# A change to a kernel

A Trainium2 kernel in raw Bass. Each change is traced through the code before it is run; then its result is given, and at the end why.

## The inputs

From the reference program:

~~~python
kernel_name = 'mk_flamingo_gated_d2_seqx_r8_74b1d4'
~~~

The reference program's inputs, by name, type and shape:

~~~text
x: float32 [4, 256, 256]
itok_BxS_13_99985: int32 [4, 256]
ctx_2048: float32 [4, 256, 256]
g_xattn: float32 [2]
g_ffn: float32 [2]
L0_ffn_w_gate: float32 [1024, 256]
L0_ffn_w_up: float32 [1024, 256]
L0_ffn_w_down: float32 [256, 1024]
L1_xattn_Wq: float32 [256, 2048]
L1_xattn_Wk: float32 [256, 2048]
L1_xattn_Wv: float32 [256, 2048]
L1_xattn_Wo: float32 [2048, 256]
L1_ffn_gate_w: float32 [32, 256]
L1_ffn_gate_bias: float32 [32]
L1_ffn_fc1_w: float32 [128, 256]
L1_ffn_fc2_w: float32 [256, 128]
L1_ffn_w1: float32 [32, 128, 128]
L1_ffn_w2: float32 [32, 128, 128]
L1_ffn_shared_up_w: float32 [512, 256]
L1_ffn_shared_down_w: float32 [256, 512]
~~~

## The kernel

This version passes the check below. Parts that the changes do not touch are left out, as marked.

~~~python
import concourse.bass as bass
from concourse import mybir
from contextlib import ExitStack
def flamingo_two_layer_kernel(nc, x, ids, ctx_t, g_xattn, g_ffn, w_gate_t, w_up_t, w_down_t,
                              w_blocks, w_tail, gate_w_t, gate_bias, fc1_t, fc2_t, ident_in, had_in, cw_scratch, k_scratch, v_scratch, out, batches):
    F32, F32R, BF16, I32 = mybir.dt.float32, mybir.dt.float32r, mybir.dt.bfloat16, mybir.dt.int32
    ALU, ACT, AX = mybir.AluOpType, mybir.ActivationFunctionType, mybir.AxisListType
    P = 128
    T, D = x.shape
    NB = batches
    S = T // NB
    NT = T // P
    DC = D // P
    NG = 2
    GN = NT // NG
    GT = T // NG
    GB = NB // NG
    INTER = w_gate_t.shape[1]
    IC = INTER // P
# ... lines 20 to 30 left out
    ROUND = 12582912.0
    RSQRT_GUESS = float(0x5F3759DF - 2**31)
    QK_SCALE = float(P) ** -0.5
    W_COUNT = float(INTER * D)
    CW_LEAST = 1e-30
    ctx = ExitStack()
    with ctx:
        def sb(name, shape, dt=F32, where=None):
            return (where or ctx).enter_context(nc.sbuf_tensor(name, shape, dt))
        def sem(name):
            return ctx.enter_context(nc.semaphore(name))
# ... lines 42 to 45 left out
        eye = sb("eye", [P, P])
        ident = eye[:, :]
# ... lines 48 to 67 left out
        before = sb("before", [P, NGRP, NGRP])
        cwT = [sb(f"cwT{g}", [P, P]) for g in range(NG)]
        early = ExitStack()
        cT_hi = sb("cT_hi", [P, DC, NB * S], F32R, early)
        cT_lo = sb("cT_lo", [P, DC, NB * S], F32R, early)
        kv_w_hi = [sb(f"kv_w_hi{i}", [P, 4 * D], F32R, early) for i in range(2)]
        kv_w_lo = [sb(f"kv_w_lo{i}", [P, 4 * D], F32R, early) for i in range(2)]
        kv_out = [sb(f"kv_out{i}", [P, 512], F32R, early) for i in range(4)]
        blk_raw = [sb(f"blk_raw{i}", [P, 4 * D], F32, early) for i in range(2)]
        wq_hi, wq_lo, wo_hi, wo_lo = [None] * 4, [None] * 4, [None] * 4, [None] * 4
        def head_weights(q, where):
            wq_hi[q] = sb(f"wq_hi{q}", [P, 4 * D], F32R, where)
            wq_lo[q] = sb(f"wq_lo{q}", [P, 4 * D], F32R, where)
            wo_hi[q] = sb(f"wo_hi{q}", [P, 4 * D], F32R, where)
            wo_lo[q] = sb(f"wo_lo{q}", [P, 4 * D], F32R, where)
        head_weights(1, early)
        region = ExitStack()
        cT_raw = sb("cT_raw", [P, DC, NB * S], F32, region)
        ids_row = sb("ids_row", [P, T], I32, region)
        ge_row = sb("ge_row", [P, NB - 1, T], I32, region)
        wraw = [sb(f"wraw{i}", [P, 2 * INTER], F32, region) for i in range(3)]
        wq8 = [sb(f"wq8_{i}", [P, 2 * INTER], BF16, region) for i in range(3)]
        ids_col = sb("ids_col", [P, NT], I32, region)
        ge_col = sb("ge_col", [P, NB - 1, NT], F32, region)
        tgm = sb("tgm", [P, NB, NT], F32, region)
        had_raw = sb("had_raw", [P, 4, P], F32, region)
        had = sb("had", [P, 2, 2 * P], F32R, region)
        wsum = sb("wsum", [P, 3], F32, region)
        wmean = sb("wmean", [P, 3], F32, region)
        wscale = sb("wscale", [P, 3], F32, region)
        fdown = sb("fdown", [P, 1], F32, region)
        am = sb("am", [P, NT], F32, region)
        am_r = sb("am_r", [P, NT], F32, region)
        am_c = sb("am_c", [P, NT], F32, region)
# ... lines 102 to 107 stand in the diff
        a_sel = sb("a_sel", [P, NG, DC, GT], F32, part)
        z_hi = sb("z_hi", [P, NG, DC, GT], F32R, part)
        z_lo = sb("z_lo", [P, NG, DC, GT], F32R, part)
        a_silu = sb("a_silu", [P, DC, GT], F32, part)
        part.close()
        part = ExitStack()
        inner = sb("inner", [P, 2, INTER], F32, part)
        fly = sb("fly", [P, INTER], F32, part)
# ... lines 116 to 121 stand in the diff
        region = ExitStack()
        head_weights(0, region)
        k_hl = [sb(f"k_hl{i}", [P, 2, GT], F32R, region) for i in range(2)]
        v_hl = [sb(f"v_hl{i}", [P, 2, GN * P], F32R, region) for i in range(2)]
        qT_hi = [sb(f"qT_hi{i}", [P, GT], F32R, region) for i in range(2)]
        qT_lo = [sb(f"qT_lo{i}", [P, GT], F32R, region) for i in range(2)]
        kv_hi = [sb(f"kv_hi{i}", [P, 512], F32R, region) for i in range(4)]
        head_weights(2, region)
        head_weights(3, region)
        probs = sb("probs", [P, GB, 2, S], F32, region)
        pT_hi = sb("pT_hi", [P, GB, 2, S], F32R, region)
        pT_lo = sb("pT_lo", [P, GB, 2, S], F32R, region)
        oT_hi = [sb(f"oT_hi{i}", [P, GT], F32R, region) for i in range(2)]
        oT_lo = [sb(f"oT_lo{i}", [P, GT], F32R, region) for i in range(2)]
        region.close()
        early.close()
        region = ExitStack()
        def keep(*tensors):
            for t in tensors:
                n = 1
                for d in t.shape[1:]:
                    n *= d
                sb("under_" + t.name, [P, n], F32, region)
        s_hi = sb("s_hi", [P, SC, GT], F32R, region)
        s_lo = sb("s_lo", [P, SC, GT], F32R, region)
        keep(*kv_w_hi, *kv_w_lo)
        xl_hi, xl_lo = [None] * NG, [None] * NG
        xl_hi[0] = sb("xl_hi0", [P, GT], F32R, region)
        xl_lo[0] = sb("xl_lo0", [P, GT], F32R, region)
        s_sq = sb("s_sq", [P, 2, GT], F32, region)
        keep(*blk_raw, wq_hi[1], wq_lo[1])
        cw_row = [sb(f"cw_row{i}", [P, GT], F32, region) for i in range(4)]
        keep(wq_hi[0], wq_lo[0])
# ... lines 155 to 181 left out
        ex_hi, ex_lo = [None] * 2, [None] * 2
        ex_hi[0] = sb("ex_hi0", [P, 4 * D], F32R, region)
        ex_lo[0] = sb("ex_lo0", [P, 4 * D], F32R, region)
        for q in (2, 3):
            keep(wq_hi[q], wq_lo[q], wo_hi[q], wo_lo[q])
        xl_hi[1] = sb("xl_hi1", [P, GT], F32R, region)
        xl_lo[1] = sb("xl_lo1", [P, GT], F32R, region)
        ex_hi[1] = sb("ex_hi1", [P, 4 * D], F32R, region)
        ex_lo[1] = sb("ex_lo1", [P, 4 * D], F32R, region)
        e_hi.append(sb("e_hi3", [P, GT], F32R, region))
        e_lo.append(sb("e_lo3", [P, GT], F32R, region))
        region.close()
        ps = ctx.enter_context(nc.psum_tensor("ps", [P, 8, 512], F32))
        ld_const, ld_had, ld_ids, ld_gates = sem("ld_const"), sem("ld_had"), sem("ld_ids"), sem("ld_gates")
        ld_ctx = [sem(f"ld_ctx{g}") for g in range(NG)]
        ld_x = [sem(f"ld_x{g}") for g in range(NG)]
        ld_w = [sem(f"ld_w{i}") for i in range(3)]
        ld_small = sem("ld_small")
        ld_blk = [sem(f"ld_blk{i}") for i in range(2)]
        ld_k = [sem(f"ld_k{i}") for i in range(2)]
        ld_v = [sem(f"ld_v{i}") for i in range(2)]
        kv_stored = [sem(f"kv_stored{i}") for i in range(4)]
        ld_cw = [sem(f"ld_cw{i}") for i in range(4)]
        cw_stored, out_stored = sem("cw_stored"), sem("out_stored")
        dve_step, pool_step = sem("dve_step"), sem("pool_step")
        set_up, h_ready, hT_filled, hT_hi_done, hT_done = (
            sem("set_up"), sem("h_ready"), sem("hT_filled"), sem("hT_hi_done"), sem("hT_done"))
        first_T_filled, first_hi_done, first_T_done = sem("first_T_filled"), sem("first_hi_done"), sem("first_T_done")
        tanh_done, masks_ready = sem("tanh_done"), sem("masks_ready")
        ctx_hi_done, ctx_done = sem("ctx_hi_done"), sem("ctx_done")
        a_filled, a_first_copied, a_taken = sem("a_filled"), sem("a_first_copied"), sem("a_taken")
        a_silu_done, z_ready, z_hi_done, z_done = sem("a_silu_done"), sem("z_ready"), sem("z_hi_done"), sem("z_done")
        y0_filled, y0_taken = sem("y0_filled"), sem("y0_taken")
# ... lines 215 to 221 stand in the diff
        fT_filled, fT_hi_done, fT_done = sem("fT_filled"), sem("fT_hi_done"), sem("fT_done")
        had_filled, s2_ready, q2_done, q2_clipped = sem("had_filled"), sem("s2_ready"), sem("q2_done"), sem("q2_clipped")
        q2T_filled, q2T_done, y1_filled, y1_taken = sem("q2T_filled"), sem("q2T_done"), sem("y1_filled"), sem("y1_taken")
        small_split = sem("small_split")
        blk_hi_done, blk_done, first_keys_done = sem("blk_hi_done"), sem("blk_done"), sem("first_keys_done")
        kv_filled, kv_taken = sem("kv_filled"), sem("kv_taken")
        kv_hi_done, kv_split = sem("kv_hi_done"), sem("kv_split")
        k_hi_done, k_done, v_hi_done, v_done = sem("k_hi_done"), sem("k_done"), sem("v_hi_done"), sem("v_done")
        q_filled, q_hi_done, q_done = sem("q_filled"), sem("q_hi_done"), sem("q_done")
        s_filled, max_done, exp_done, rsum_done, probs_done = (
            sem("s_filled"), sem("max_done"), sem("exp_done"), sem("rsum_done"), sem("probs_done"))
        p_filled, p_hi_done, p_done = sem("p_filled"), sem("p_hi_done"), sem("p_done")
        o_filled, o_hi_done, o_done = sem("o_filled"), sem("o_hi_done"), sem("o_done")
        y2_filled, y2_taken = sem("y2_filled"), sem("y2_taken")
        logit_filled, logit_exp = sem("logit_filled"), sem("logit_exp")
        xl_filled, xl_hi_done, xl_done = sem("xl_filled"), sem("xl_hi_done"), sem("xl_done")
        su_filled, su_relu, su_hi_done, su_taken, s_done = (
            sem("su_filled"), sem("su_relu"), sem("su_hi_done"), sem("su_taken"), sem("s_done"))
        sd_added = sem("sd_added")
        ln_counted, ln_ready = sem("ln_counted"), sem("ln_ready")
        sc_done, sbias_done, gtop_done, masked_done, left_done, wsel_done, wden_done = (
            sem("sc_done"), sem("sbias_done"), sem("gtop_done"), sem("masked_done"), sem("left_done"), sem("wsel_done"), sem("wden_done"))
        cw_ready, cwT_filled, cwT_done = sem("cw_ready"), sem("cwT_filled"), sem("cwT_done")
        up_filled, root_done, e_hi_done, e_sq_done, down_done = (
            sem("up_filled"), sem("root_done"), sem("e_hi_done"), sem("e_sq_done"), sem("down_done"))
        low_by_pool, low_by_dve = sem("low_by_pool"), sem("low_by_dve")
        yl_done, y4_filled, y4_taken = sem("yl_done"), sem("y4_filled"), sem("y4_taken")
        block = ctx.enter_context(nc.Block())
        Q_BANK, S_BANK, P_BANK, O_BANK, Y_BANK = [0, 1], [2, 3], [4, 5], 1, [6, 7]
        Y0_PAIR = [6, 0, 2, 6, 0, 2, 6, 0]
        UP_BANK = [2, 3, 4, 5]
        BLOCKS = [("K", 0), ("V", 0), ("K", 1), ("V", 1), ("K", 2), ("Q", 0), ("K", 3), ("O", 0), ("V", 2), ("Q", 1), ("V", 3),
                  ("O", 1), ("V", 0), ("Q", 2), ("K", 1), ("O", 2), ("V", 1), ("Q", 3), ("K", 2), ("V", 2), ("O", 3),
# ... lines 255 to 346 left out
        def _(sp):
# ... lines 348 to 359 left out
            sp.dma_start(eye[:, :], ident_in).then_inc(ld_const, 16)
# ... lines 361 to 376 left out
            def store(key):
                for k in fills(key):
# ... lines 379 to 381 left out
                    for part, src in ((1, kv_out[k % 4]),) if raw else ((0, kv_hi[k % 4]), (1, kv_out[k % 4])):
                        src = src[:, :].bitcast(F32)
                        if kind == "K":
                            dst = k_scratch[g, 4 * quad + n, :, part, :]
                        else:
                            dst = v_scratch[g, 4 * quad:4 * quad + 4, :, part, n, :].rearrange("h p d -> p h d")
# ... lines 388 to 470 left out
        def _(pool):
# ... lines 472 to 477 left out
            def block_low(j):
                pool.wait_ge(blk_hi_done, j + 1)
                hi, lo = block_parts(j)
                nc.gpsimd.tensor_tensor(lo[:, :], blk_raw[j % 2][:, :], hi[:, :].bitcast(F32), ALU.subtract).then_inc(blk_done, 1)
            def key_low(u):
                if u < NU and is_raw(u, "K"):
                    pool.wait_ge(k_hi_done, raws(u, "K"))
                    k = k_hl[u % 2]
                    nc.gpsimd.tensor_tensor(k[:, 1, :], k[:, 1, :].bitcast(F32), k[:, 0, :].bitcast(F32), ALU.subtract).then_inc(k_done, 1)
            def value_low(u):
                if u < NU and is_raw(u, "V"):
                    pool.wait_ge(v_hi_done, raws(u, "V"))
                    v = v_hl[u % 2]
                    nc.gpsimd.tensor_tensor(v[:, 1, :], v[:, 1, :].bitcast(F32), v[:, 0, :].bitcast(F32), ALU.subtract).then_inc(v_done, 1)
            pool.wait_ge(blk_hi_done, 1)
            for n in range(4):
                s = slice(n * D, (n + 1) * D)
                nc.gpsimd.tensor_tensor(kv_w_lo[0][:, s], blk_raw[0][:, s], kv_w_hi[0][:, s].bitcast(F32), ALU.subtract)\
# ... lines 496 to 500 left out
            for i in range(3):
# ... lines 502 to 504 left out
                own(nc.gpsimd.tensor_scalar(wraw[i][:, :], wraw[i][:, :], wscale[:, i:i + 1], ROUND, ALU.mult, ALU.add))
                own(nc.gpsimd.tensor_scalar(wraw[i][:, :], wraw[i][:, :], ROUND + 1.0, ROUND - 1.0, ALU.min, ALU.max))
                nc.gpsimd.tensor_scalar(wq8[i][:, :], wraw[i][:, :], -ROUND, 1.0, ALU.add, ALU.mult).then_inc(w_ternary, 1)
# ... lines 508 to 515 left out
            nc.gpsimd.tensor_tensor(gw_lo[:, :, :], gw_raw[:, :, :], gw_hi[:, :, :].bitcast(F32), ALU.subtract)
            nc.gpsimd.tensor_tensor(fc1_lo[:, :, :], fc1_raw[:, :, :], fc1_hi[:, :, :].bitcast(F32), ALU.subtract).then_inc(small_split, 1)
# ... lines 518 to 520 left out
            for n in range(NT):
# ... lines 522 to 524 left out
                half = INTER // 2
                src = inner[:, n % 2, :]
                nc.gpsimd.tensor_tensor(fly[:, 0:half], src[:, 0:half], src[:, half:INTER], ALU.add)
                nc.gpsimd.tensor_tensor(fly[:, half:INTER], src[:, 0:half], src[:, half:INTER], ALU.subtract).then_inc(fly_step, 1)
# ... lines 529 to 532 left out
                nc.gpsimd.tensor_tensor(d[:, :, 1], f[:, :, 0], f[:, :, 1], ALU.subtract).then_inc(fly_done, 1)
# ... lines 534 to 551 left out
            def shared_low(n):
                pool.wait_ge(su_taken, n + 1)
                nc.gpsimd.tensor_tensor(s_lo[:, n % SC, :], s_sq[:, n % 2, :], s_hi[:, n % SC, :].bitcast(F32), ALU.subtract)\
# ... lines 555 to 574 left out
            def mask_groups(g):
# ... lines 576 to 579 left out
                own(G.tensor_tensor(cmp[:, :, :, :], other, own_score, ALU.subtract))
# ... lines 581 to 597 left out
            def choose(g):
                pool.wait_ge(left_done, g + 1)
                own(G.tensor_tensor(sel[:, :, :], masked[:, :, :], left[:, :, :], ALU.subtract))
# ... lines 601 to 644 left out
            def expert_low(i):
# ... lines 646 to 652 left out
                nc.gpsimd.tensor_tensor(e_lo[i % 4][:, :], e_sq[i % 2][:, :], e_hi[i % 4][:, :].bitcast(F32), ALU.subtract)\
# ... lines 654 to 679 left out
        def _(act):
            def norm_hi(k, g, bank):
                act.wait_ge(hT_filled, k * NG + g + 1)
                nc.scalar.activation(hT_hi[:, :, g * GT:(g + 1) * GT], ps[:, bank:bank + 2, :], ACT.Copy).then_inc(hT_hi_done, 1)
            def block_high(j):
# ... lines 685 to 691 left out
                elif j >= UNIT_OF_BLOCK[0]:
                    act.wait_ge(y2_filled, 4)
                nc.scalar.activation(block_parts(j)[0][:, :], blk_raw[j % 2][:, :], ACT.Copy).then_inc(blk_hi_done, 1)
            def take(key):
                for k in fills(key):
                    act.wait_ge(kv_filled, k + 1)
                    if k >= 4:
                        act.wait_ge(kv_stored[k % 4], 16 * stores_into(k % 4, k - 1))
                    if k < FRONT_UNITS:
                        nc.scalar.activation(kv_out[k % 4][:, :].bitcast(F32), ps[:, fill_bank(k), :], ACT.Copy).then_inc(kv_taken, 1)
                    else:
                        nc.scalar.activation(kv_hi[k % 4][:, :], ps[:, fill_bank(k), :], ACT.Copy).then_inc(kv_hi_done, 1)
            for g in range(NG):
                s = slice(g * GT, (g + 1) * GT)
                act.wait_ge(ld_ctx[g], 16)
                nc.scalar.activation(cT_hi[:, :, s], cT_raw[:, :, s], ACT.Copy).then_inc(ctx_hi_done, 1)
                if g == 0:
                    block_high(0)
            take("s0")
            for c, (filled, done) in enumerate(((first_T_filled, first_hi_done), (hT_filled, hT_hi_done))):
                act.wait_ge(filled, 1)
                nc.scalar.activation(hT_hi[:, c, 0:GT], ps[:, 6 + c, :], ACT.Copy).then_inc(done, 1)
            take("s1")
            def sum_weight(i):
                act.wait_ge(ld_w[i], 16)
                return nc.scalar.activation(wq8[i][:, :], wraw[i][:, :], ACT.Abs, accum_out=wsum[:, i:i + 1])
            def first_expert(g):
                act.wait_ge(a_filled, NB * g + 1)
                nc.scalar.activation(a_sel[:, g, :, :], ps[:, 2:4, :], ACT.Copy).then_inc(a_first_copied, 1)
            sum_weight(0)
            first_expert(0)
            sum_weight(1)
            act.wait_ge(ld_gates, 32)
# ... lines 725 to 733 stand in the diff
                    take("a11")
                    block_high(1)
                act.wait_ge(a_taken, (NB - 1) * (g + 1))
                nc.scalar.activation(a_silu[:, :, :], a_sel[:, g, :, :], ACT.Silu).then_inc(a_silu_done, 1)
                act.wait_ge(z_ready, g + 1)
                nc.scalar.activation(z_hi[:, g, :, :], a_sel[:, g, :, :], ACT.Copy).then_inc(z_hi_done, 1)
            take("y2")
            take("y6")
            block_high(2)
# ... lines 743 to 749 stand in the diff
                    nc.scalar.activation(k_hl[u % 2][:, 0, :], k_hl[u % 2][:, 1, :].bitcast(F32), ACT.Copy).then_inc(k_hi_done, 1)
            def value_high(u):
                if u < NU and is_raw(u, "V"):
                    act.wait_ge(ld_v[u % 2], 16 * (u // 2 + 1))
                    nc.scalar.activation(v_hl[u % 2][:, 0, :], v_hl[u % 2][:, 1, :].bitcast(F32), ACT.Copy).then_inc(v_hi_done, 1)
            def query_high(u):
                act.wait_ge(q_filled, u + 1)
                nc.scalar.activation(qT_hi[u % 2][:, :], ps[:, Q_BANK[u == 1], :], ACT.Copy, scale=QK_SCALE).then_inc(q_hi_done, 1)
            tokens_back(0)
            for i in range(NT + 3):
                if i < NT:
                    act.wait_ge(gate_filled, i + 1)
                    b = pair_of["G", i]
                    nc.scalar.activation(inner[:, i % 2, :], ps[:, b:b + 2, :], ACT.Silu, scale=c_gate[:, i:i + 1])\
                        .then_inc(silu_done, 1)
                    take("g" + str(i))
                    take("u" + str(i))
                if i < 2:
                    block_high(3 + i)
                if i == GN - 1:
                    tokens_back(1)
# ... lines 771 to 777 stand in the diff
                    nc.scalar.activation(fT_hi[:, :, :], ps[:, b:b + 2, :], ACT.Copy).then_inc(fT_hi_done, 1)
                if i == 1:
# ... lines 780 to 785 stand in the diff
                if i == 2:
                    take("f1")
                    block_high(5)
                elif i == 3:
                    block_high(6)
                elif i == 5:
                    key_high(0)
                elif i == 6:
                    value_high(0)
                elif i == 7:
                    key_high(1)
                    block_high(7)
                elif i == NT:
                    take("d5")
                elif i == NT + 1:
                    take("c6")
                    norm_hi(1, 0, pair_of["N", 0])
                    take("d6")
            query_high(0)
            query_high(1)
            block_high(8)
            block_high(9)
            def exponent(u, b):
                act.wait_ge(max_done, GB * u + b + 1)
                for t in range(2):
                    last = nc.scalar.activation(probs[:, b, t, :], ps[:, S_BANK[b], t * S:(t + 1) * S], ACT.Exp,
                                                bias=nmax[:, b, t:t + 1], accum_out=esum[:, b, t:t + 1])
                last.then_inc(exp_done, 1)
            def probs_high(u, b):
                act.wait_ge(p_filled, GB * u + b + 1)
                nc.scalar.activation(pT_hi[:, b, :, :].rearrange("p k q -> p (k q)"), ps[:, P_BANK[b], :], ACT.Copy).then_inc(p_hi_done, 1)
            def output_high(u):
                act.wait_ge(o_filled, u + 1)
                nc.scalar.activation(oT_hi[u % 2][:, :], ps[:, O_BANK, :], ACT.Copy).then_inc(o_hi_done, 1)
            def norm_chunk_high(g, c, bank, n):
                act.wait_ge(hT_filled, n)
                nc.scalar.activation(hT_hi[:, c, g * GT:(g + 1) * GT], ps[:, bank, :], ACT.Copy).then_inc(hT_hi_done, 1)
# ... lines 823 to 826 left out
            def latent_high(g, bank):
# ... lines 828 to 831 left out
                nc.scalar.activation(xl_hi[g][:, :], ps[:, bank, :], ACT.Copy).then_inc(xl_hi_done, 1)
# ... lines 833 to 838 left out
            def weights_back(g, bank):
                act.wait_ge(cwT_filled, g + 1)
                nc.scalar.activation(cwT[g][:, :], ps[:, bank, 0:P], ACT.Copy).then_inc(cwT_done, 1)
# ... lines 842 to 893 left out
            for i in range(NI):
# ... lines 895 to 899 left out
                if i == E + 1:
                    act.wait_ge(down_done, E)
                    nc.scalar.activation(yl[0][:, :], ps[:, 0, :], ACT.Copy).then_inc(yl_done, 2)
# ... lines 903 to 905 left out
            for half in range(2):
                s = slice(half * 2 * P, (half + 1) * 2 * P)
                nc.scalar.activation(yl[1][:, s], ps[:, 1, s], ACT.Copy).then_inc(yl_done, 1)
        @block.vector
        def _(dve):
# ... lines 911 to 926 left out
            def newton(t0, t1, count):
                v, y, t = ln_v[:, t0:t1], ln_y[:, t0:t1], ln_t[:, t0:t1]
                for _ in range(count):
                    own(V.scalar_tensor_tensor(t, y, 0.5, y, ALU.mult, ALU.mult))
                    own(V.tensor_tensor(t, t, v, ALU.mult))
                    own(V.scalar_tensor_tensor(y, t, 1.5, y, ALU.subtract, ALU.mult))
# ... lines 933 to 935 left out
            def scaled(g):
                for n in range(g * GN, (g + 1) * GN):
                    last = V.tensor_scalar(h[:, n, :], xr[:, n, :], mv[:, n, 0:1], ln_y[:, n:n + 1], ALU.subtract, ALU.mult)
# ... lines 939 to 945 left out
            def norm_lo(k, g, bank):
                dve.wait_ge(hT_hi_done, k * NG + g + 1)
                s = slice(g * GT, (g + 1) * GT)
                V.tensor_tensor(hT_lo[:, :, s], ps[:, bank:bank + 2, :], hT_hi[:, :, s].bitcast(F32), ALU.subtract).then_inc(hT_done, 1)
            def context_low(g):
                s = slice(g * GT, (g + 1) * GT)
                dve.wait_ge(ctx_hi_done, g + 1)
                V.tensor_tensor(cT_lo[:, :, s], cT_raw[:, :, s], cT_hi[:, :, s].bitcast(F32), ALU.subtract).then_inc(ctx_done, 1)
# ... lines 954 to 959 left out
            for c, (hi_done, done) in enumerate(((first_hi_done, first_T_done), (hT_hi_done, hT_done))):
                dve.wait_ge(hi_done, 1)
                V.tensor_tensor(hT_lo[:, c, 0:GT], ps[:, 6 + c, :], hT_hi[:, c, 0:GT].bitcast(F32), ALU.subtract).then_inc(done, 1)
# ... lines 963 to 971 left out
            for e in range(1, NB - 1):
                V.tensor_tensor(tgm[:, e, :], ge_col[:, e - 1, :], ge_col[:, e, :], ALU.subtract)
# ... lines 974 to 981 left out
            for g in range(NG):
# ... lines 983 to 990 left out
                        last = V.copy_predicated(a_sel[:, g, c, :], ge_row[:, e - 1, s], ps[:, b + c, :])
                    last.then_inc(a_taken, 1)
                    if g == 0 and e == 2:
                        norm_lo(0, 1, 6)
                    if g == 0 and e == 3:
                        gates_and_means()
                    dve.wait_ge(a_taken, (NB - 1) * g + e)
                dve.wait_ge(a_silu_done, g + 1)
                V.tensor_tensor(a_sel[:, g, :, :], a_sel[:, g, :, :], a_silu[:, :, :], ALU.mult).then_inc(z_ready, 1)
                dve.wait_ge(z_hi_done, g + 1)
                V.tensor_tensor(z_lo[:, g, :, :], a_sel[:, g, :, :], z_hi[:, g, :, :].bitcast(F32), ALU.subtract).then_inc(z_done, 1)
            def add_experts(tiles, counted=None):
                before = {}
                for e in range(NB):
                    for n in tiles:
                        if e == 0:
                            dve.wait_ge(y0_filled, n + 1)
                        else:
                            dve.wait_ge(dve_step, before[n])
                        ins = V.scalar_tensor_tensor(xr[:, n, :], ps[:, Y0_PAIR[n] + e // 2, (e % 2) * D:(e % 2 + 1) * D],
                                                     tgm[:, e, n:n + 1], xr[:, n, :], ALU.mult, ALU.add)
                        if e < NB - 1:
                            steps[0] += 1
                            before[n] = steps[0]
                            ins.then_inc(dve_step, 1)
                        else:
                            ins.then_inc(y0_taken, 1)
                    if e == 0 and counted is not None:
                        dve.wait_ge(y0_taken, counted + 1)
                        stats(counted)
            def quantise(g):
                s = slice(g * GN, (g + 1) * GN)
                own(V.tensor_reduce(am[:, s], h[:, s, :], AX.X, ALU.max, apply_absolute_value=True))
# ... lines 1024 to 1036 stand in the diff
            def query_low(u):
                dve.wait_ge(q_hi_done, u + 1)
                V.scalar_tensor_tensor(qT_lo[u % 2][:, :], ps[:, Q_BANK[u == 1], :], QK_SCALE, qT_hi[u % 2][:, :].bitcast(F32),
                                       ALU.mult, ALU.subtract).then_inc(q_done, 1)
            def probs_low(u, b):
                dve.wait_ge(p_hi_done, GB * u + b + 1)
                V.tensor_tensor(pT_lo[:, b, :, :].rearrange("p k q -> p (k q)"), ps[:, P_BANK[b], :],
                                pT_hi[:, b, :, :].rearrange("p k q -> p (k q)").bitcast(F32), ALU.subtract).then_inc(p_done, 1)
            def output_low(u):
                dve.wait_ge(o_hi_done, u + 1)
                V.tensor_tensor(oT_lo[u % 2][:, :], ps[:, O_BANK, :], oT_hi[u % 2][:, :].bitcast(F32), ALU.subtract).then_inc(o_done, 1)
            def take_max(u, b):
                dve.wait_ge(s_filled, GB * u + b + 1)
                V.tensor_reduce(nmax[:, b, :], ps[:, S_BANK[b], :].rearrange("p (t k) -> p t k", t=2), AX.X, ALU.max,
                                negate=True).then_inc(max_done, 1)
            def invert_sum(u, b):
                dve.wait_ge(exp_done, GB * u + b + 1)
                V.reciprocal(rsum[:, b, :], esum[:, b, :]).then_inc(rsum_done, 1)
            def add_attention(n):
                dve.wait_ge(y2_filled, n // 2 + 1)
                V.scalar_tensor_tensor(xr[:, n, :], ps[:, Y_BANK[n % GN // 2], (n % 2) * D:(n % 2 + 1) * D], tg[:, 1:2],
                                       xr[:, n, :], ALU.mult, ALU.add).then_inc(y2_taken, 1)
            def count(n):
                dve.wait_ge(y2_taken, n + 1)
                return stats(n)
            def aggregate(g):
                for n in range(g * GN, (g + 1) * GN):
                    last = V.bn_aggr(mv[:, n, :], st[:, n, :])
                last.then_inc(ln_counted, 1)
            def normalise(k, tiles):
                dve.wait_ge(ln_ready, k + tiles[0] // GN)
                for n in tiles:
                    last = V.tensor_scalar(h[:, n, :], xr[:, n, :], mv[:, n, 0:1], ln_y[:, n:n + 1], ALU.subtract, ALU.mult)
                return last
            def fill_low(key):
                for k in fills(key):
                    dve.wait_ge(kv_hi_done, k + 1 - FRONT_UNITS)
                    V.tensor_tensor(kv_out[k % 4][:, :], ps[:, fill_bank(k), :], kv_hi[k % 4][:, :].bitcast(F32),
                                    ALU.subtract).then_inc(kv_split, 1)
            def norm_chunk_low(g, c, bank, n):
                dve.wait_ge(hT_hi_done, n)
                s = slice(g * GT, (g + 1) * GT)
                V.tensor_tensor(hT_lo[:, c, s], ps[:, bank, :], hT_hi[:, c, s].bitcast(F32), ALU.subtract).then_inc(hT_done, 1)
            def latent_low(g, bank):
                dve.wait_ge(xl_hi_done, g + 1)
                V.tensor_tensor(xl_lo[g][:, :], ps[:, bank, :], xl_hi[g][:, :].bitcast(F32), ALU.subtract).then_inc(xl_done, 1)
# ... lines 1083 to 1137 left out
            for i in range(NT + 3):
                if i == NT + 2:
                    query_low(0)
                    query_low(1)
                if i < NT:
                    b = pair_of["U", i]
                    dve.wait_ge(silu_done, i + 1)
                    dve.wait_ge(up_values_filled, i + 1)
                    V.tensor_tensor(inner[:, i % 2, :], inner[:, i % 2, :], ps[:, b:b + 2, :].rearrange("p a n -> p (a n)"),
                                    ALU.mult).then_inc(inner_done, 1)
                if i == 0:
                    quantise(1)
                if 0 <= i - 2 < NT:
                    n = i - 2
                    b, a = pair_of["H", n], am2[:, n % 2, :]
                    dve.wait_ge(had_filled, n + 1)
                    own(V.tensor_reduce(a[:, 0:1], ps[:, b:b + 2, :], AX.XY, ALU.max, apply_absolute_value=True))
                    own(V.tensor_scalar(a[:, 1:2], a[:, 0:1], c_up[:, n:n + 1], Q_EPS, ALU.mult, ALU.max))
                    own(V.reciprocal(a[:, 0:1], a[:, 1:2]))
                    V.tensor_scalar(a[:, 2:3], a[:, 0:1], 128.0, c_up[:, n:n + 1], ALU.mult, ALU.mult).then_inc(s2_ready, 1)
                    V.tensor_scalar(a[:, 3:4], a[:, 1:2], fdown[:, 0:1], None, ALU.mult)
                if i == NT:
                    newton(0, GN, 1)
                if 0 <= i - 1 < NT:
                    n = i - 1
                    b = pair_of["F", n]
                    dve.wait_ge(fT_hi_done, n + 1)
                    V.tensor_tensor(fT_lo[:, :, :].rearrange("p c t -> p (c t)"), ps[:, b:b + 2, :].rearrange("p a n -> p (a n)"),
                                    fT_hi[:, :, :].rearrange("p c t -> p (c t)").bitcast(F32), ALU.subtract).then_inc(fT_done, 1)
                if 0 <= i - 3 < NT:
                    n = i - 3
                    dve.wait_ge(y1_filled, n + 1)
                    dve.wait_ge(dve_step, steps[0])
                    V.scalar_tensor_tensor(xr[:, n, :], ps[:, pair_of["C", n], 0:D], am2[:, n % 2, 3:4], xr[:, n, :],
# ... lines 1172 to 1178 stand in the diff
                if i == NT - 1:
                    factors_begin(0, GN)
                elif i == NT:
                    newton(0, GN, 2)
                    scaled(0).then_inc(h_ready, 1)
                elif i == NT + 1:
                    norm_lo(1, 0, pair_of["N", 0])
                elif i == NT + 2:
                    own(last)
            for u in range(NU + 1):
                if u == 1:
                    fill_low("e0")
                if u < NU:
                    take_max(u, 0)
                if u > 1:
                    fill_low("e" + str(u - 1))
                if u:
                    step_task_low("e" + str(u - 1))
                if u == NH + 2:
                    add_attention(0)
                    add_attention(1)
                if u:
                    probs_low(u - 1, 0)
                if u < NU:
                    take_max(u, 1)
                fill_low("m" + str(u))
                step_task_low("m" + str(u))
                if u == NH + 2:
                    add_attention(2)
                    add_attention(3)
                if u:
                    probs_low(u - 1, 1)
                if u < NU:
# ... lines 1212 to 1251 left out
            def expert_low(i):
# ... lines 1253 to 1257 left out
                V.tensor_tensor(e_lo[i % 4][:, :], ps[:, UP_BANK[i % 4], :], e_hi[i % 4][:, :].bitcast(F32), ALU.subtract)\
# ... lines 1259 to 1310 left out
        def _(pe):
            mm = nc.tensor.matmul
            def product(dst, lhs, rhs, first=True, last=True, check=True):
                (l_hi, l_lo), (r_hi, r_lo) = lhs, rhs
                kw = {} if check else {"skip_group_check": True}
                mm(dst, l_lo, r_hi, start=first, stop=False, **kw)
                mm(dst, l_hi, r_lo, start=False, stop=False, **kw)
                return mm(dst, l_hi, r_hi, start=False, stop=last, **kw)
# ... lines 1319 to 1321 left out
            def transpose_norm(k, g, bank):
                pe.wait_ge(h_ready, k * NG + g + 1)
                for c in range(DC):
                    for j in range(GN):
                        last = nc.tensor.transpose(ps[:, bank + c, j * P:(j + 1) * P], h[:, g * GN + j, c * P:(c + 1) * P], ident)
# ... lines 1327 to 1399 left out
            def probs_back(u, b):
# ... lines 1401 to 1406 left out
                for k in range(2):
                    for t in range(2):
                        last = nc.tensor.transpose(ps[:, P_BANK[b], k * S + t * P:k * S + (t + 1) * P],
                                                   probs[:, b, t, k * P:(k + 1) * P], ident)
# ... lines 1411 to 1438 left out
                at = slice(u % 4 * D, (u % 4 + 1) * D)
                for n in (2 * half, 2 * half + 1):
                    last = product(ps[:, Y_BANK[half], n % 2 * D:(n % 2 + 1) * D],
                                   both(oT_hi[u % 2], oT_lo[u % 2], A, slice(n * P, (n + 1) * P)), both(wo_hi[quad], wo_lo[quad], A, at),
                                   head == 0 and n % 2 == 0, head == NH - 1 and n % 2 == 1, check=False)
                if head == NH - 1:
                    last.then_inc(y2_filled, 1)
            w_gate = wq8[0][:, :].rearrange("p (c n) -> p c n", c=DC)
            w_up = wq8[1][:, :].rearrange("p (c n) -> p c n", c=DC)
            w_down = wq8[2][:, :].rearrange("p (c n) -> p c n", c=IC)
            freed = {"Q": q1T_done, "G": silu_done, "U": inner_done, "C": y1_taken, "H": q2_done, "F": fT_done, "N": hT_done}
            def wait_freed(user):
                done = user[1] + 1
                if user[0] == "N":
                    done += NG
                pe.wait_ge(freed[user[0]], done)
            def fill(u, n):
                if u == "W":
                    fill_units(n)
                    return
                if u == "P":
                    query(n)
                    return
                if u != "D":
                    b, user = pair_of[u, n], user_before[u, n]
                    if user:
                        wait_freed(user)
                    else:
                        if b in Y0_PAIR:
                            pe.wait_ge(y0_taken, NT - Y0_PAIR[::-1].index(b))
                        if b == 0:
                            pe.wait_ge(kv_taken, FILL_AT["f1"][-1] + 1)
                        elif b == 4:
# ... lines 1472 to 1480 stand in the diff
                    pe.wait_ge(scales_ready, n // GN + 1)
                    pe.wait_ge(w_ternary, 1 if u == "G" else 2)
                    w = w_gate if u == "G" else w_up
                    for half in range(2):
                        for d in range(DC):
                            last = mm(ps[:, b + half, :], qT[:, n // GN, d, n % GN * P:(n % GN + 1) * P],
                                      w[:, d, half * 512:(half + 1) * 512], start=(d == 0), stop=(d == DC - 1))
                    last.then_inc(gate_filled if u == "G" else up_values_filled, 1)
                elif u == "F":
                    pe.wait_ge(fly_done, n + 1)
                    for c in range(IC):
                        last = nc.tensor.transpose(ps[:, b + c // 4, (c % 4) * P:(c % 4 + 1) * P], inner[:, n % 2, c * P:(c + 1) * P], ident)
                    last.then_inc(fT_filled, 1)
                elif u == "H":
                    pe.wait_ge(fT_done, n + 1)
                    pe.wait_ge(had_copied, 1)
                    for k in range(IC // 2):
                        dst = ps[:, b + k // 2, (k % 2) * 2 * P:(k % 2 + 1) * 2 * P]
                        for m, part in enumerate((fT_lo, fT_hi)):
                            for a in range(2):
                                last = mm(dst, part[:, 2 * k + a, :], had[:, a, :], start=(m + a == 0), stop=(m + a == 2))
                    last.then_inc(had_filled, 1)
                elif u == "N":
                    transpose_norm(1, n, b)
# ... lines 1505 to 1511 stand in the diff
                    pe.wait_ge(w_ternary, 3)
                    for c in range(IC):
                        last = mm(ps[:, pair_of["C", n], 0:D], q2T[:, c, :], w_down[:, c, :], start=(c == 0), stop=(c == IC - 1))
                    last.then_inc(y1_filled, 1)
            fill_units("s0")
            pe.wait_ge(ld_const, 16)
            transpose_norm(0, 0, 6)
            fill_units("s1")
            for g in range(NG):
                if g:
                    pe.wait_ge(hT_done, 2)
                for e in range(NB):
                    if g == 0 and e % 2 == 0:
                        pe.wait_ge(ctx_done, e // 2 + 1)
                    if e >= 2 or g:
                        before_e = (e - 2) % NB
                        before_g = g if e >= 2 else g - 1
                        if before_e == 0:
                            pe.wait_ge(a_first_copied, before_g + 1)
                        else:
                            pe.wait_ge(a_taken, (NB - 1) * before_g + before_e)
                    for f in range(DC):
                        for c in range(DC):
                            if g == 0 and e == 0 and f == 0:
                                pe.wait_ge(hT_done if c else first_T_done, 1)
                            last = product(ps[:, 2 + 2 * (e % 2) + f, :],
                                           both(cT_hi, cT_lo, A, c, slice(e * S + f * P, e * S + (f + 1) * P)),
                                           both(hT_hi, hT_lo, A, c, slice(g * GT, (g + 1) * GT)), c == 0, c == DC - 1)
                    last.then_inc(a_filled, 1)
                    if g == 0 and e == 2:
                        transpose_norm(0, 1, 6)
                    if g == 0 and e == 3:
                        pe.wait_ge(set_up, 1)
                        pe.wait_ge(wsum_done, 1)
                        pe.wait_ge(hT_done, 2)
                        mm(ps[:, 7, 0:3], ones[:, :], wsum[:, :], start=True, stop=True).then_inc(wtot_filled, 1)
# ... lines 1548 to 1585 left out
            def do_task(g, task, bank):
                kind, n = task
                s = slice(g * GT, (g + 1) * GT)
                if kind in "MN":
                    half = 1 if kind == "M" else g
                    pe.wait_ge(h_ready, 2 * NG if kind == "M" else 2 * NG + g + 1)
                    for j in range(GN):
                        last = nc.tensor.transpose(ps[:, bank, j * P:(j + 1) * P], h[:, half * GN + j, n * P:(n + 1) * P], ident)
# ... lines 1594 to 1614 left out
                else:
                    pe.wait_ge(cw_ready, g + 1)
                    nc.tensor.transpose(ps[:, bank, 0:P], cw[:, :, :].rearrange("p n e -> p (n e)"), ident).then_inc(cwT_filled, 1)
# ... lines 1618 to 1670 left out
            def routed_out(g, n):
# ... lines 1672 to 1674 left out
                last = mm(ps[:, bank, at], yl[g][:, n * P:(n + 1) * P], fc2[:, :], start=False, stop=ends, skip_group_check=True)
# ... lines 1676 to 1717 left out
def kernel(**inputs):
# ... lines 1719 to 1722 left out
    B, S, D = a["x"].shape
    T, P = B * S, 128
# ... lines 1725 to 1735 left out
    arrays = {
# ... lines 1737 to 1753 left out
        "ident": np.eye(P, dtype=np.float32),
# ... lines 1755 to 1767 left out
~~~

## The check

Each version is built for the chip and then run in the instruction-level simulator with its race detector on. The run must end, and the outputs must be finite and agree with the reference within bounds. A version can fail by a data race, a semaphore race, a deadlock, NaN or inf, wrong values, a read of memory that it has not written, or a refusal by the build. The simulator fills memory that was never written with NaN and refuses most reads of bytes that still belong to an earlier tile.

## Change 1, to the kernel above

~~~diff
--- before.py
+++ after.py
@@ -102,6 +102,8 @@
         c_gate = sb("c_gate", [P, NT], F32, region)
         c_up = sb("c_up", [P, NT], F32, region)
         qtok = sb("qtok", [P, GN, D], F32, region)
+        q1 = sb("q1", [P, GN, D], BF16, region)
+        eye_b = sb("eye_b", [P, P], BF16, region)
         qT = sb("qT", [P, NG, DC, GT], BF16, region)
         am2 = sb("am2", [P, 2, 4], F32, region)
         part = ExitStack()
@@ -116,6 +118,7 @@
         fT_hi = sb("fT_hi", [P, IC, P], F32R, part)
         fT_lo = sb("fT_lo", [P, IC, P], F32R, part)
         q2 = sb("q2", [P, INTER], F32, part)
+        q2_b = sb("q2_b", [P, INTER], BF16, part)
         q2T = sb("q2T", [P, IC, P], BF16, part)
         part.close()
         region.close()
@@ -215,7 +218,7 @@
         wsum_done, wtot_filled, wscale_done, w_ternary = (
             sem("wsum_done"), sem("wtot_filled"), sem("wscale_done"), sem("w_ternary"))
         q1_ready, q1T_filled, q1T_done = sem("q1_ready"), sem("q1T_filled"), sem("q1T_done")
-        had_copied = sem("had_copied")
+        had_copied, eye_copied = sem("had_copied"), sem("eye_copied")
         gate_filled, up_values_filled, silu_done, inner_done = sem("gate_filled"), sem("up_values_filled"), sem("silu_done"), sem("inner_done")
         fly_step, fly_done = sem("fly_step"), sem("fly_done")
         scales_ready = sem("scales_ready")
@@ -725,9 +728,11 @@
             nc.scalar.activation(tg[:, :], gl[:, :], ACT.Tanh).then_inc(tanh_done, 1)
             norm_hi(0, 1, 6)
             sum_weight(2).then_inc(wsum_done, 1)
+            act.wait_ge(ld_const, 16)
             act.wait_ge(ld_had, 16)
             nc.scalar.activation(had[:, :, :].rearrange("p a n -> p (a n)"), had_raw[:, :, :].rearrange("p a n -> p (a n)"), ACT.Copy)\
                 .then_inc(had_copied, 1)
+            nc.scalar.activation(eye_b[:, :], eye[:, :], ACT.Copy).then_inc(eye_copied, 1)
             for g in range(NG):
                 if g:
                     first_expert(g)
@@ -743,7 +748,7 @@
             def tokens_back(g):
                 act.wait_ge(q1T_filled, g + 1)
                 b = pair_of["Q", g]
-                nc.scalar.activation(qT[:, g, :, :], ps[:, b:b + 2, :], ACT.Copy, bias=-ROUND).then_inc(q1T_done, 1)
+                nc.scalar.activation(qT[:, g, :, :], ps[:, b:b + 2, :], ACT.Copy).then_inc(q1T_done, 1)
             def key_high(u):
                 if u < NU and is_raw(u, "K"):
                     act.wait_ge(ld_k[u % 2], 16 * (u // 2 + 1))
@@ -771,7 +776,7 @@
                 if 0 <= i - 3 < NT:
                     act.wait_ge(q2T_filled, i - 2)
                     b = pair_of["C", i - 3]
-                    nc.scalar.activation(q2T[:, :, :], ps[:, b:b + 2, :], ACT.Copy, bias=-ROUND).then_inc(q2T_done, 1)
+                    nc.scalar.activation(q2T[:, :, :], ps[:, b:b + 2, :], ACT.Copy).then_inc(q2T_done, 1)
                 if 0 <= i - 1 < NT:
                     act.wait_ge(fT_filled, i)
                     b = pair_of["F", i - 1]
@@ -780,6 +785,8 @@
                     take("f0")
                 if 0 <= i - 2 < NT:
                     act.wait_ge(s2_ready, i - 1)
+                    if i > 2:
+                        act.wait_ge(q2_clipped, i - 2)
                     b = pair_of["H", i - 2]
                     nc.scalar.activation(q2[:, :], ps[:, b:b + 2, :], ACT.Copy,
                                          scale=am2[:, i % 2, 2:3], bias=ROUND).then_inc(q2_done, 1)
@@ -1024,13 +1031,13 @@
                 own(V.tensor_scalar(am[:, s], am[:, s], Q_EPS, None, ALU.max))
                 own(V.reciprocal(am_r[:, s], am[:, s]))
                 own(V.tensor_scalar(am_r[:, s], am_r[:, s], 128.0, None, ALU.mult))
-                if g:
-                    dve.wait_ge(q1T_filled, g)
                 for n in range(GN):
                     last = V.tensor_scalar(qtok[:, n, :], h[:, g * GN + n, :], am_r[:, g * GN + n:g * GN + n + 1], ROUND,
                                            ALU.mult, ALU.add)
                 own(last)
-                V.tensor_scalar(qtok[:, :, :], qtok[:, :, :], ROUND + 127.0, ROUND - 128.0, ALU.min, ALU.max).then_inc(q1_ready, 1)
+                if g:
+                    dve.wait_ge(q1T_filled, g)
+                V.tensor_scalar(q1[:, :, :], qtok[:, :, :], ROUND, 127.0, ALU.subtract, ALU.min).then_inc(q1_ready, 1)
                 own(V.tensor_scalar(am_c[:, s], am[:, s], 1.0 / 128.0, None, ALU.mult))
                 V.tensor_scalar(c_up[:, s], am_c[:, s], wmean[:, 1:2], None, ALU.mult)
                 V.tensor_scalar(c_gate[:, s], am_c[:, s], wmean[:, 0:1], None, ALU.mult).then_inc(scales_ready, 1)
@@ -1172,7 +1179,9 @@
                                            ALU.mult, ALU.add).then_inc(y1_taken, 1)
                 if 0 <= i - 2 < NT:
                     dve.wait_ge(q2_done, i - 1)
-                    V.tensor_scalar(q2[:, :], q2[:, :], ROUND + 127.0, ROUND - 128.0, ALU.min, ALU.max).then_inc(q2_clipped, 1)
+                    if n:
+                        dve.wait_ge(q2T_filled, n)
+                    V.tensor_scalar(q2_b[:, :], q2[:, :], ROUND, 127.0, ALU.subtract, ALU.min).then_inc(q2_clipped, 1)
                 if 0 <= i - 3 < NT:
                     dve.wait_ge(y1_taken, i - 2)
                     last = stats(i - 3)
@@ -1472,9 +1481,10 @@
                             pe.wait_ge(kv_taken, FILL_AT["y6"][-1] + 1)
                 if u == "Q":
                     pe.wait_ge(q1_ready, n + 1)
+                    pe.wait_ge(eye_copied, 1)
                     for c in range(DC):
                         for j in range(GN):
-                            last = nc.tensor.transpose(ps[:, b + c, j * P:(j + 1) * P], qtok[:, j, c * P:(c + 1) * P], ident)
+                            last = mm(ps[:, b + c, j * P:(j + 1) * P], q1[:, j, c * P:(c + 1) * P], eye_b[:, :], start=True, stop=True)
                     last.then_inc(q1T_filled, 1)
                 elif u in "GU":
                     pe.wait_ge(q1T_done, n // GN + 1)
@@ -1505,7 +1515,8 @@
                 elif u == "C":
                     pe.wait_ge(q2_clipped, n + 1)
                     for c in range(IC):
-                        last = nc.tensor.transpose(ps[:, b + c // 4, (c % 4) * P:(c % 4 + 1) * P], q2[:, c * P:(c + 1) * P], ident)
+                        last = mm(ps[:, b + c // 4, (c % 4) * P:(c % 4 + 1) * P], q2_b[:, c * P:(c + 1) * P], eye_b[:, :],
+                                  start=True, stop=True)
                     last.then_inc(q2T_filled, 1)
                 else:
                     pe.wait_ge(q2T_done, n + 1)
~~~

### Trace

1. The diff, hunk by hunk.
 - SBUF: `q1` [P, GN, D] BF16 and `eye_b` [P, P] BF16 enter `region` before `qT`. `q2_b` [P, INTER] BF16 enters the second `part` before `q2T`.
 - Semaphore `eye_copied` is created.
 - ACT: `wait_ge(ld_const, 16)` and a copy of `eye` into `eye_b`. `bias=-ROUND` goes from the copies into `qT` and `q2T`. A wait on `q2_clipped` comes before the `q2` write.
 - DVE: `quantise` moves its `q1T_filled` wait and writes `q1`. The clip of `q2` writes `q2_b` after a new `if n:` wait on `q2T_filled`.
 - PE: "Q" and "C" become bf16 matmuls against `eye_b`, and "Q" waits on `eye_copied`.

2. Sizes. The two-bank reads of `ps` and `c // 4` give D = 256, GT = 512, INTER = 1024, GN = 4, NT = 8. `q1` is 4·256·2 = 2048 bytes, `eye_b` 256, `q2_b` 2048. Within the part, `inner` takes 0-8 KiB, `fly` 8-12, `fT_hi` 12-16, `fT_lo` 16-20, `q2` 20-24, `q2_b` 24-26, `q2T` 26-28. The first part is 8+8+8+4 = 28 KiB, so the peak grows by about 2.25 KiB. The persistent tensors are partly left out and no total can be formed.

3. What lay under the new names? `q2_b` and `q2T` sit on `a_silu`, the last 4 KiB of the first part. DVE reads `a_silu` in the multiply that increments `z_ready`. ACT waits on `z_ready` before it goes on, and DVE waits on `z_hi_done`, which follows. Both writers are therefore ordered after that read.

4. Could a later region's tensor land on `eye_b` while PE still reads it? `eye_b` lies roughly 70 KiB into the region, under `head_weights(3)`. Those blocks (("Q", 3) and later) are split after ACT's `range(NT + 3)` loop, whose trip i = 10 holds `act.wait_ge(q2T_filled, i - 2)`, that is 8. The last read of `eye_b` is then complete. The shift meets no printed early writer.

5. Who writes `eye_b`, and from what? `sp.dma_start(eye[:, :], ident_in).then_inc(ld_const, 16)` fills `eye`, and ACT now waits for 16 before copying. PE waits on `eye_copied` at "Q", which precedes any "C" because gate work needs `q1T_done`. Identity entries are exact in bf16.

6. Arithmetic of the new first quantisation. `qtok` = x·128/amax + ROUND. Then subtract ROUND and take min with 127. Magnitude is at most 128 after rounding, so the lower clip at -128 has nothing to do, and integers to 128 are exact in bf16. A matmul computes lhsT.T @ rhs, as the Trainium skill's TensorE page states. With lhsT = `q1[:, j, c*P:(c+1)*P]` and rhs = identity, the result is the [d, token] block the transpose gave. Each `start=True` clears bits across the bank, not data, and nothing accumulates, so neighbouring blocks survive. Values agree.

7. Does moving the `q1T_filled` wait expose `qtok`? For g = 1, `qtok` is overwritten before the wait. PE no longer reads `qtok`, only `q1`. DVE's own read of `qtok` at g = 0 precedes the later `own(...)` waits on the same engine. The `q1` write still comes after `q1T_filled` reaches 1.

8. ACT's new wait. Trip i writes `q2` for tile i-2. At i = 3 it needs `q2_clipped` ≥ 1, which is the clip of tile 0. At i = 9 it needs 7, the clip of tile 6. That is the reader of the previous contents of `q2`, so the count fits.

9. DVE's new wait reads `if n:` and `dve.wait_ge(q2T_filled, n)`. Which value does `n` hold there? The block guarded by `if 0 <= i - 2 < NT:` around the clip does not assign `n`. Its value comes from the last assignment above it in the same loop body: `n = i - 2` in the "H" block, then `n = i - 1` in the "F" block, then `n = i - 3` in the "C" block when i ≥ 3. All lines from the loop head to the clip are printed.

10. Trip i = 2 by hand. The "H" block sets n = 0 and issues `s2_ready`. `if 0 <= i - 1 < NT` holds, so n = 1 and `fT_lo` is written. `if 0 <= i - 3 < NT` is 0 <= -1, false, so n stays 1. The clip block waits `q2_done` ≥ 1, then `if n:` is true with n = 1, and DVE waits `q2T_filled` ≥ 1. Intended for tile 0 was no wait at all.

11. Who can bring `q2T_filled` to 1? Its only printed increment is PE's "C" branch, `last.then_inc(q2T_filled, 1)`. Before "C" of tile 0, PE runs `pe.wait_ge(q2_clipped, n + 1)`, i.e. ≥ 1. The only increment of `q2_clipped` is the DVE clip, which sits behind the wait of step 10 on the same in-order queue. The cycle is DVE waiting on PE's tile 0 and PE waiting on DVE's tile 0. `q2_clipped` is 0 at that point, since i = 2 is the first trip that reaches the clip.

12. Later trips, for completeness. At i = 3, n = 0 and there is no wait. At i = 9, n = 6 and the wait is for 6, although tile 7 needs 7. The preceding `dve.wait_ge(y1_filled, n + 1)` is for 7, which follows "C" of tile 6 on PE, so the order would hold anyway. These trips are never reached.

13. Weighing. Space, values, `eye_b` and the region overlays raise no fault in the printed lines. The stale `n` makes DVE at i = 2 wait for a transpose that its own next instruction must release, on every schedule, with no dependence on timing. The run is expected to stop there, with ACT, Pool and SP then stalling behind DVE and PE.

Verdict before the run: it deadlocks (chance of passing: 3 in 100).

### Result

The version deadlocked.

~~~text
DeadlockException: Deadlock detected!
simulate(): machine quiescent with 24 timeline(s) still parked — deadlock:
  core 0 I-148: parked on SemWait { wait: SyncWait { sync_type: semaphore, id: 180, ant_name: Some("blk_done"), wait_mode: sem_ge_imm, wait_value: Some(7), wait_reg: None }, receive_overhead_ns: 0 }
  core 0 I-1580: parked on SemWait { wait: SyncWait { sync_type: semaphore, id: 174, ant_name: Some("q2T_filled"), wait_mode: sem_ge_imm, wait_value: Some(1), wait_reg: None }, receive_overhead_ns: 8 }
  core 0 I-3007: parked on SemWait { wait: SyncWait { sync_type: semaphore, id: 174, ant_name: Some("q2T_filled"), wait_mode: sem_ge_imm, wait_value: Some(1), wait_reg: None }, receive_overhead_ns: 7 }
  core 0 I-4930: parked on SemWait { wait: SyncWait { sync_type: semaphore, id: 173, ant_name: Some("q2_clipped"), wait_mode: sem_ge_imm, wait_value: Some(1), wait_reg: None }, receive_overhead_ns: 29 }
[cut]
~~~

## Trying a fix

Step 11 found the cycle: `q2_clipped` at 1 is PE's "C" wait for tile 0, and one of the two `q2T_filled` waits at 1 is DVE's under step 10's stale `n`; the other is likely ACT's. The guard and count must come from `i`.

~~~diff
--- before.py
+++ after.py
@@ -1180,6 +1180,6 @@
                 if 0 <= i - 2 < NT:
                     dve.wait_ge(q2_done, i - 1)
-                    if n:
-                        dve.wait_ge(q2T_filled, n)
+                    if i > 2:
+                        dve.wait_ge(q2T_filled, i - 2)
                     V.tensor_scalar(q2_b[:, :], q2[:, :], ROUND, 127.0, ALU.subtract, ALU.min).then_inc(q2_clipped, 1)
                 if 0 <= i - 3 < NT:
~~~

At i = 2 DVE no longer waits, so the clip of tile 0 releases PE. From i = 3 to 9 the wait runs from 1 to 7, each count already implied by the earlier `y1_filled` wait for `i - 2`, so it adds no cycle. Every uncounted increment needs the next clip. Space passed the build. What remains is a value or overlay fault that the deadlock hid, likely only in left-out lines. Chance of passing: 88 in 100.

The patched version passed the check.

The run confirms that the counts taken from `i` free the clip of tile 0 and that the check finds no second fault behind it, with the new buffers and the other edits kept; the patched version was not run on a chip. The patch cures the cycle and gives up no part of the change. From i = 3 the wait adds no order, since `dve.wait_ge(y1_filled, n + 1)` already implies it. By the printed lines the new wait could also be dropped, which no run tested.

## Why change 1 failed

A wait placed on an in-order queue before the only increment that its own release depends on can never be met; the rule comes from the code. Before the change the clip waited only for `q2_done`, and ACT took `q2T_filled` for the previous tile before it rewrote `q2`. A chip would hang too (not run): the Trainium skill's page on debugging hangs lists unsatisfiable semaphore waits as a cause.

The trace in hindsight. The forecast was right, by the real cause. Steps 9 to 11 decided it, and they hold.

To carry over. When a wait in an unrolled loop takes its guard or its count from a loop-body variable, find that variable's last assignment before the wait on each trip, including the trips where a guarded block that assigns it is skipped.
